# A change to a kernel

A Trainium2 kernel in Tile for eight cores. Each change is traced through the code before it is run; then its result is given, and at the end why.

## The inputs

From the reference program:

~~~python
kernel_name = 'mk_seq_preln_d1_jaxref_r4_bbffd6'
~~~

The reference program's inputs, by name, type and shape, before any split over the cores:

~~~text
L0_attn_hidden_states: bfloat16 [16, 1024, 256]
L0_attn_in_proj_w: bfloat16 [1024, 256]
L0_attn_conv_w: bfloat16 [512, 1, 4]
L0_attn_conv_b: bfloat16 [512]
L0_attn_x_proj_w: bfloat16 [192, 128]
L0_attn_dt_proj_w: bfloat16 [512, 16]
L0_attn_dt_proj_b: bfloat16 [512]
L0_attn_A_log: bfloat16 [512, 16]
L0_attn_Dskip: bfloat16 [512]
L0_attn_out_proj_w: bfloat16 [256, 512]
L0_ffn_w_gate: bfloat16 [704, 256]
L0_ffn_w_up: bfloat16 [704, 256]
L0_ffn_w_down: bfloat16 [256, 704]
~~~

## The kernel

This version passes the check below. Lines that stand in the diff are not repeated here, as marked.

~~~python
import concourse.bass as bass
import concourse.tile as tile
from concourse import mybir
ACT = mybir.ActivationFunctionType
ALU = mybir.AluOpType
AX = mybir.AxisListType
F32 = mybir.dt.float32
BF = mybir.dt.bfloat16
I16 = mybir.dt.int16
I32 = mybir.dt.int32
T = 512
NT = T // 128
NJ = T // 32
NC = 4
H, N, D, DM, FI = 4, 16, 128, 256, 704
EPS = 1e-5
GROUPS = [list(range(8))]
ALL8 = ("core_a", "core_b", "hbm")
def input_shard_spec():
    return {
        "L0_attn_hidden_states": (ALL8, None, None),
        "L0_ffn_w_gate": (ALL8, None),
        "L0_ffn_w_up": (ALL8, None),
        "L0_ffn_w_down": (ALL8, None),
    }
def kernel(tc, ins, outs):
    nc = tc.nc
    V, G, S, PE = nc.vector, nc.gpsimd, nc.scalar, nc.tensor
    hs = ins["L0_attn_hidden_states"]
    out = outs[0]
    with (
        tc.sbuf_pool(name="const", bufs=1) as cp,
        tc.sbuf_pool(name="wload", bufs=1) as wl,
# ... lines 34 to 51 stand in the diff
            return pmm.tile([128, 1024], BF, name="mm", tag="mm")
        def copy(dst, src):
            S.activation(dst, src, ACT.Copy)
        def load_x(c):
            b, q = divmod(c, 2)
            x = big.tile([128, NT, DM], BF, name="x", tag="x", bufs=3)
            nc.sync.dma_start(out=x[:], in_=hs[b, q * T:(q + 1) * T, :].rearrange("(a p) k -> p a k", p=128))
            return x
        x0 = load_x(0)
        win = sp.tile([128, 8, DM], BF, name="win", tag="s4", bufs=3)
        wsrc = ins["L0_attn_in_proj_w"][:, :].rearrange("(a p) k -> p a k", p=128)
        nc.sync.dma_start(out=win[:, 0:4], in_=wsrc[:, 0:4])
        cw = cp.tile([128, H, 4], BF, name="cw")
        nc.scalar.dma_start(out=cw[:], in_=ins["L0_attn_conv_w"][:, :, :].rearrange("(h p) o k -> p h (o k)", p=128))
        xw = cp.tile([96, 2, 128], BF, name="xw")
        nc.scalar.dma_start(out=xw[:], in_=ins["L0_attn_x_proj_w"][:, :].rearrange("(a p) k -> p a k", p=96))
        dtw = cp.tile([128, H, 16], BF, name="dtw")
        nc.scalar.dma_start(out=dtw[:], in_=ins["L0_attn_dt_proj_w"][:, :].rearrange("(h p) k -> p h k", p=128))
        alog = cp.tile([128, H, N], BF, name="alog")
        nc.scalar.dma_start(out=alog[:], in_=ins["L0_attn_A_log"][:, :].rearrange("(h p) k -> p h k", p=128))
        cb = cp.tile([128, H], BF, name="cb")
        dtb = cp.tile([128, H], BF, name="dtb")
        dsk = cp.tile([128, H], BF, name="dsk")
        with nc.allow_non_contiguous_dma(reason="small per-channel vectors"):
            nc.scalar.dma_start(out=cb[:], in_=ins["L0_attn_conv_b"][:].rearrange("(h p) -> p h", p=128))
            nc.scalar.dma_start(out=dtb[:], in_=ins["L0_attn_dt_proj_b"][:].rearrange("(h p) -> p h", p=128))
            nc.scalar.dma_start(out=dsk[:], in_=ins["L0_attn_Dskip"][:].rearrange("(h p) -> p h", p=128))
        nc.sync.dma_start(out=win[:, 4:8], in_=wsrc[:, 4:8])
        wo = sp.tile([128, 2, 1024], BF, name="wo", tag="cc", bufs=2)
        nc.sync.dma_start(out=wo[:, :, 0:512], in_=ins["L0_attn_out_proj_w"][:, :].rearrange("(a p) k -> p a k", p=128))
        wgu = wl.tile([88, 2, DM], BF, name="wgu")
        nc.sync.dma_start(out=wgu[:, 0, :], in_=ins["L0_ffn_w_gate"][:, :])
        nc.sync.dma_start(out=wgu[:, 1, :], in_=ins["L0_ffn_w_up"][:, :])
        wdn = wl.tile([128, 176], BF, name="wdn")
        nc.sync.dma_start(out=wdn[:], in_=ins["L0_ffn_w_down"][:, :].rearrange("m (s f) -> (m s) f", s=4))
        ident = cp.tile([128, 128], BF, name="ident")
        G.memset(ident[:], 0.0)
        G.affine_select(out=ident[:], in_=ident[:], compare_op=ALU.not_equal, fill=1.0,
# ... lines 90 to 102 stand in the diff
            inv = wl.tile([128, 16], F32, name="qinv")
            V.tensor_reduce(sc[0:p, 0:nb], x3, AX.X, ALU.max, apply_absolute_value=True)
            V.tensor_scalar(sc[0:p, 0:nb], sc[0:p, 0:nb], 1.0 / 6.0, 1e-12, ALU.mult, ALU.max)
            V.reciprocal(inv[0:p, 0:nb], sc[0:p, 0:nb])
            V.tensor_scalar(inv[0:p, 0:nb], inv[0:p, 0:nb], 1.0 - 2.0 ** -22, None, ALU.mult)
            v = wl.tile([128, 256], F32, name="qv")
            m = wl.tile([128, 256], F32, name="qm")
            vv, mm = v[0:p, 0:nb * 16], m[0:p, 0:nb * 16]
            v3 = vv.rearrange("p (b i) -> p b i", i=16)
            V.tensor_tensor(v3, x3, inv[0:p, 0:nb].unsqueeze(2).to_broadcast([p, nb, 16]), ALU.mult)
            V.tensor_scalar(mm.bitcast(I32), vv.bitcast(I32), 0x7F800000, None, ALU.bitwise_and)
            V.tensor_scalar(mm, mm, 1.0, 6291456.0, ALU.max, ALU.mult)
            V.tensor_tensor(vv, vv, mm, ALU.add)
            V.tensor_tensor(vv, vv, mm, ALU.subtract)
            if half:
                V.tensor_scalar(sc[0:p, 0:nb], sc[0:p, 0:nb], 0.5, None, ALU.mult)
            V.tensor_tensor(dst.rearrange("p (b i) -> p b i", i=16), v3,
                            sc[0:p, 0:nb].unsqueeze(2).to_broadcast([p, nb, 16]), ALU.mult)
        def quant_a(dst, src, nb, last):
            x3 = src.rearrange("p (b i) -> p b i", i=16)
            x4 = src.rearrange("p (b r j) -> p b r j", r=8, j=2)
            sc = wk.tile([128, 64], F32, name="asc", bufs=3)
            inv = wk.tile([128, 64], F32, name="ainv", bufs=3)
            sc2 = wk.tile([128, 64, 2], BF, name="asc2", bufs=3)
            inv2 = wk.tile([128, 64, 2], BF, name="ainv2", bufs=3)
            V.tensor_reduce(sc[:, 0:nb], x3, AX.X, ALU.max, apply_absolute_value=True)
            yield
            V.tensor_scalar(sc[:, 0:nb], sc[:, 0:nb], 1.0 / 6.0, 1e-12, ALU.mult, ALU.max)
            yield
            V.reciprocal(inv[:, 0:nb], sc[:, 0:nb])
            copy(sc2[:, 0:nb, :], sc[:, 0:nb].unsqueeze(2).to_broadcast([128, nb, 2]))
            yield
            V.tensor_copy(inv2[:, 0:nb, :], inv[:, 0:nb].unsqueeze(2).to_broadcast([128, nb, 2]))
            yield
            v = wk.tile([128, 1024], BF, name="av", bufs=2)
            m = wk.tile([128, 1024], BF, name="am", bufs=2)
            vv, mm = v[:, 0:nb * 16], m[:, 0:nb * 16]
            v4 = vv.rearrange("p (b r j) -> p b r j", r=8, j=2)
            V.tensor_tensor(v4, x4, inv2[:, 0:nb, :].unsqueeze(2).to_broadcast([128, nb, 8, 2]), ALU.mult)
            yield
            V.tensor_scalar(mm.bitcast(I16), vv.bitcast(I16), 0x7F80, None, ALU.bitwise_and)
            yield
            V.tensor_scalar(mm, mm, 1.0, 96.0, ALU.max, ALU.mult)
            yield
            V.tensor_tensor(vv, vv, mm, ALU.add)
            yield
            V.tensor_tensor(vv, vv, mm, ALU.subtract)
            yield
            E = V if last else G
            E.tensor_tensor(dst.rearrange("p (b r j) -> p b r j", r=8, j=2), v4,
                            sc2[:, 0:nb, :].unsqueeze(2).to_broadcast([128, nb, 8, 2]), ALU.mult)
            yield
        aneg = cp.tile([128, H * N], F32, name="aneg")
        wct = cp.tile([128, H, 4, 2, 128], BF, name="wct")
        wzt = cp.tile([128, H, 2, 128], BF, name="wzt")
        xwt = cp.tile([128, 192], BF, name="xwt")
        dtwt = cp.tile([16, H, 128], BF, name="dtwt")
        wot = cp.tile([128, H, 2, 128], BF, name="wot")
        dd = cp.tile([128, H, 128], BF, name="dd")
        def transposes(srcs, parts, dst):
            p = srcs[0].shape[0]
            ps = bank_bf()
            for i, s in enumerate(srcs):
                PE.transpose(ps[0:parts, i * p:(i + 1) * p], s, ident[0:p, 0:p])
            copy(dst, ps[0:parts, 0:len(srcs) * p])
        def prep_conv(h):
            ws = sp.tile([128, 8, DM], BF, name="ws", tag="sc", bufs=2)
            for k in range(4):
                V.tensor_scalar(ws[:, k, :], win[:, h, :], cw[:, h, k:k + 1], None, ALU.mult)
            transposes([ws[:, k, kb * 128:(kb + 1) * 128] for k in range(4) for kb in range(2)], 128,
                       wct[:, h].rearrange("p a b c -> p (a b c)"))
        def layernorm(src, dst):
            st = wk.tile([128, NT, 6], F32, name="lnst")
            mv = wk.tile([128, NT, 2], F32, name="lnmv")
            rs = wk.tile([128, NT], F32, name="lnrs")
            for i in range(NT):
                V.bn_stats(st[:, i, :], src(i))
                if i:
                    V.bn_aggr(mv[:, i - 1, :], st[:, i - 1, :])
                if i % 2:
                    yield
            V.bn_aggr(mv[:, NT - 1, :], st[:, NT - 1, :])
            yield
            V.tensor_scalar(rs[:], mv[:, :, 1], EPS, None, ALU.add)
            yield
            G.tensor_tensor(rs[:], rs[:], neghalf[:, 0:NT], ALU.pow)
            yield
            yield
            yield
            for i in range(NT):
                V.tensor_scalar(dst(i), src(i), mv[:, i, 0:1], rs[:, i:i + 1], ALU.subtract, ALU.mult)
                if i % 2:
                    yield
        xnt_of = {}
        fr = {}
        def g_front(c):
            first = c == 0
            x = x0 if first else load_x(c)
            xn = wk.tile([128, NT, DM], BF, name="xn", bufs=1)
            yield from layernorm(lambda i: x[:, i, :], lambda i: xn[:, i, :])
            if first:
                prep_conv(0)
            xnt = big.tile([128, 2, 3 + T], BF, name="xnt", tag="xnt", bufs=2)
            if c % 2 == 0:
                G.memset(xnt[:, :, 0:3], 0.0)
            else:
                G.tensor_copy(xnt[:, :, 0:3], xnt_of[c - 1][:, :, T:T + 3])
            yield from take(1)
            ps = bank_bf()
            for kb in range(2):
                for i in range(NT):
                    PE.transpose(ps[:, (kb * NT + i) * 128:(kb * NT + i + 1) * 128], xn[:, i, kb * 128:(kb + 1) * 128], ident[:])
            yield
            copy(xnt[:, :, 3:3 + T], ps[:].rearrange("p (a b) -> p a b", a=2))
# ... lines 217 to 344 stand in the diff
            h, n = divmod(r, N)
            return c, h, n
        def emit_cc(slot):
            c, h, n = where(slot * NG)
# ... lines 349 to 376 stand in the diff
            s4 = s4_of.pop(slot)
            if q == 0:
                copy(carry[b][:, h * N + n:h * N + n + NG], s4[:, :, T - 1])
            sc = sp.tile([128, NG, T], BF, name="sc", tag="sc", bufs=2)
            G.tensor_tensor(sc[:], s4[:], cc_of.pop(slot)[:], ALU.mult)
            sc_of[slot] = sc
        def emit_y(slot, k):
            c, h, n = where(slot * NG + k)
            if n == 0:
                y_of[c, h] = py.tile([128, T], F32, name="y")
# ... lines 387 to 396 stand in the diff
            last = c == NC - 1
            x2 = big.tile([128, NT, DM], F32, name="x2", tag="x2", bufs=1)
            for i2 in range(NT // 2):
                yield from take(1)
                ps = bank_f32([128, 2, DM])
                for a in range(2):
                    i = 2 * i2 + a
                    for h in range(H):
                        PE.matmul(ps[:, a, :], f["yz"][h][:, i * 128:(i + 1) * 128], wot[:, h].rearrange("p a b -> p (a b)"),
                                  start=(h == 0), stop=False)
                    PE.matmul(ps[:, a, :], ident[:], f["x"][:, i, :], start=False, stop=True)
                yield
                copy(x2[:, 2 * i2:2 * i2 + 2, :], ps[:])
                give(1)
            yield
            xn2 = wk.tile([128, NT, DM], BF, name="xn2", tag="xnq", bufs=2)
            yield from layernorm(lambda i: x2[:, i, :], lambda i: xn2[:, i, :])
            xq = wk.tile([128, NT, DM], BF, name="xq", tag="xnq", bufs=2)
            yield from quant_a(xq[:].rearrange("p a k -> p (a k)"), xn2[:].rearrange("p a k -> p (a k)"), 64, last)
            yield from take(1)
            ps = bank_bf()
            for kb in range(2):
                for i in range(NT):
                    PE.transpose(ps[:, (kb * NT + i) * 128:(kb * NT + i + 1) * 128], xq[:, i, kb * 128:(kb + 1) * 128], ident[:])
            yield
            xqt = big.tile([128, 2, T], BF, name="xqt", tag="xqt", bufs=1)
            copy(xqt[:].rearrange("p a b -> p (a b)"), ps[:])
            give(1)
            f["x2"], f["xqt"] = x2, xqt
            yield
        wall = cp.tile([128, 8, 608], BF, name="wall")
        def g_weights():
            mine = wl.tile([128, 608], BF, name="mine")
            G.memset(mine[:], 0.0)
            wq = wl.tile([88, 2, DM], BF, name="wq")
            for a in range(2):
                quant_w(wq[:, a, :], wgu[:, a, :], 16, 88, a == 0)
                yield
            wdq = wl.tile([128, 176], BF, name="wdq")
            quant_w(wdq[:], wdn[:], 11, 128, False)
            yield
            yield from take(1)
            ps = bank_bf()
            for a in range(2):
                for kb in range(2):
                    o = (a * 2 + kb) * 88
                    PE.transpose(ps[:, o:o + 88], wq[:, a, kb * 128:(kb + 1) * 128], ident[0:88, 0:88])
            yield
            copy(mine[:, 0:352], ps[:, 0:352])
            give(1)
            yield from take(1)
            ps = bank_bf()
            for fb in range(2):
                PE.transpose(ps[0:88, fb * 128:(fb + 1) * 128], wdq[:, fb * 88:(fb + 1) * 88], ident[:])
            yield
            copy(mine[0:88, 352:608].rearrange("p (s f m) -> p f s m", s=4, f=2),
                 ps[0:88, 0:256].rearrange("p (f m s) -> p f s m", f=2, s=4))
            give(1)
            yield
            yield
            with tc.collective(replica_groups=GROUPS, shared_outs=[wall[:]], sems=1) as cc:
                (recv,) = cc.sems
                inc = cc.remote_dma_broadcast_einops(wall[:], mine[:], remote_sem=recv, repeat="R p f -> S p R f")
                cc.wait_inc(recv, inc, acquire=[wall[:]])
            yield
        def g_ffn(c, i):
            f = fr[c]
            last = c == NC - 1
            b, q = divmod(c, 2)
            hh = wk.tile([128, 2, 352], BF, name="hh", bufs=2)
            def mm(half):
                gp = bank_f32([128, 4, 88])
                up = bank_f32([128, 4, 88])
                for a, ps in ((0, gp), (1, up)):
                    for kb in range(2):
                        o = (a * 2 + kb) * 88
                        PE.matmul(ps[:], f["xqt"][:, kb, i * 128:(i + 1) * 128], wall[:, half * 4:half * 4 + 4, o:o + 88],
                                  start=(kb == 0), stop=(kb == 1))
                return gp, up
            for half in range(2):
                yield from take(2)
                gp, up = mm(half)
                yield
                th = wk.tile([128, 352], F32, name="th", bufs=2)
                ub = wk.tile([128, 352], BF, name="ub", bufs=2)
                S.activation(th[:], gp[:].rearrange("p a b -> p (a b)"), ACT.Tanh)
                copy(ub[:], up[:].rearrange("p a b -> p (a b)"))
                yield
                sg = wk.tile([128, 352], BF, name="sg", bufs=2)
                V.scalar_tensor_tensor(sg[:], th[:], 1.0, gp[:].rearrange("p a b -> p (a b)"), ALU.add, ALU.mult)
                give(2)
                yield
                V.tensor_tensor(hh[:, half, :], sg[:], ub[:], ALU.mult)
            yield
            hq = wk.tile([128, FI], BF, name="hq", bufs=2)
            yield from quant_a(hq[:], hh[:].rearrange("p a b -> p (a b)"), 44, last)
            if not last:
                yield
            yield from take(1)
            ps = bank_bf()
            for k in range(8):
                PE.transpose(ps[0:88, k * 128:(k + 1) * 128], hq[:, k * 88:(k + 1) * 88], ident[:])
            yield
            hqt = wk.tile([88, 8, 128], BF, name="hqt", bufs=2)
            copy(hqt[:].rearrange("p a b -> p (a b)"), ps[0:88, :])
            give(1)
            yield
            yield from take(1)
            ps = bank_f32([128, 8, 32])
            for k in range(8):
                PE.matmul(ps[:], hqt[:, k, :], wall[0:88, :, 352 + k * 32:352 + (k + 1) * 32], start=(k == 0), stop=(k == 7))
            yield
            o = big.tile([128, DM], BF, name="o", tag="o", bufs=2)
            V.tensor_tensor(o[:], ps[:].rearrange("p a b -> p (a b)"), f["x2"][:, i, :], ALU.add)
            give(1)
            yield
            yield
            every = big.tile([128, 8, DM], BF, name="every", tag="every", bufs=2)
            with tc.collective(replica_groups=GROUPS, shared_outs=[every[:]], sems=1) as cc:
                (recv,) = cc.sems
                inc = cc.remote_dma_broadcast_einops(every[:], o[:], remote_sem=recv, repeat="R p f -> S p R f")
                cc.wait_inc(recv, inc, acquire=[every[:]])
            dst = out[:, :, :].rearrange("(r b) (q a p) k -> b q a p r k", b=2, q=2, p=128)[b, q]
            nc.sync.dma_start(out=dst[i], in_=every[:])
            yield
        def run(*gens):
            gens = list(gens)
            while gens:
                for g in list(gens):
                    if next(g, "end") == "end":
# ... lines 527 to 546 stand in the diff
                blocked = bool(ffn_wait) or any(t == "f" for t, _ in active)
# ... lines 548 to 598 stand in the diff
~~~

## The check

Each version is built for the chip and then run in the instruction-level simulator with its race detector on. The run must end, and the outputs must be finite and agree with the reference within bounds. A version can fail by a data race, a semaphore race, a deadlock, NaN or inf, wrong values, a read of memory that it has not written, or a refusal by the build. The simulator fills memory that was never written with NaN and refuses most reads of bytes that still belong to an earlier tile. Tile gives a tile its slot at its first write; tiles of one tag take their slots in the order in which the code first writes them, while other ready work may be reordered; a deadlock over slots is found when the kernel is built.

## Change 1, to the kernel above

~~~diff
--- before.py
+++ after.py
@@ -34,18 +34,19 @@
         tc.sbuf_pool(name="big", bufs=2) as big,
         tc.sbuf_pool(name="work", bufs=2) as wk,
         tc.sbuf_pool(name="ssm", bufs=2) as sp,
-        tc.psum_pool(name="pmm", bufs=4) as pmm,
-        tc.psum_pool(name="pb", bufs=3) as pb,
+        tc.psum_pool(name="pmm", bufs=3) as pmm,
+        tc.psum_pool(name="pb", bufs=2) as pb,
         tc.psum_pool(name="py", bufs=1) as py,
         tc.tile_pool(name="dram", bufs=2, space=bass.MemoryType.DRAM) as dp,
     ):
         live = [0]
         def take(k):
-            while live[0] + k > 4:
+            while live[0] + k > 3:
                 yield
             live[0] += k
         def give(k):
             live[0] -= k
+        NG = 4
         def bank_f32(shape):
             return pmm.tile(shape, F32, name="mmf", tag="mm")
         def bank_bf():
@@ -90,13 +91,13 @@
                         base=0, pattern=[[-1, 128]], channel_multiplier=1)
         neghalf = cp.tile([128, 8], F32, name="neghalf")
         G.memset(neghalf[:], -0.5)
-        m32 = cp.tile([128, 32], BF, name="m32")
-        G.memset(m32[:], 0.0)
-        for g in range(4):
-            G.affine_select(out=m32[:], in_=m32[:], compare_op=ALU.not_equal, fill=1.0,
-                            base=-32 * g, pattern=[[-1, 32]], channel_multiplier=1)
-        mask = cp.tile([128, 32, N], BF, name="mask")
-        G.tensor_copy(mask[:], m32[:].unsqueeze(2).to_broadcast([128, 32, N]))
+        zero = sp.tile([128, NG, T], BF, name="zero", tag="s4", bufs=3)
+        G.memset(zero[:], 0.0)
+        bd_d = [dp.tile([H, 32 * 8208], BF, name=f"bd_d{i}", bufs=1) for i in range(2)]
+        def zero_dram():
+            for t in bd_d:
+                for h in range(H):
+                    nc.scalar.dma_start(out=t[h, 0:32 * 8192].rearrange("(p f) -> p f", p=128), in_=zero[:].rearrange("p a b -> p (a b)"))
         def quant_w(dst, src, nb, p, half):
             x3 = src.rearrange("p (b i) -> p b i", i=16)
             sc = wl.tile([128, 16], F32, name="qsc")
@@ -217,128 +218,129 @@
             give(1)
             xnt_of[c] = xnt
             yield
-            xhs, zss, ccs, deltas, dus = [], [], [], [], []
-            for h in range(H):
-                if first and h:
-                    prep_conv(h)
-                if h % 2 == 0:
-                    yield from take(2)
+            xh = big.tile([128, H, T], BF, name="xh", tag="xh", bufs=2)
+            zs = big.tile([128, H, T], BF, name="zs", tag="zs", bufs=2)
+            delta = big.tile([128, H, T], BF, name="delta", tag="delta", bufs=2)
+            bt = big.tile([128, NJ * N], BF, name="bt", tag="bt", bufs=1)
+            bd = big.tile([128, NJ, 32, N], BF, name="bd", tag="bd", bufs=2)
+            dut = big.tile([128, NJ, 128], BF, name="dut", tag="dut", bufs=2)
+            f = fr[c] = dict(x=x, xh=xh, zs=zs, cc={}, delta=delta, bd=bd, dut=dut, yz=[])
+            bdd = bd_d[c % 2]
+            groups = [[0], [1, 2, 3]] if first else [[0, 1, 2, 3]]
+            for gi, grp in enumerate(groups):
+                lo, hi = grp[0], grp[-1] + 1
+                for h in grp:
+                    if first and h:
+                        prep_conv(h)
+                    yield from take(1)
+                    ps = bank_f32([128, 512])
+                    for k in range(4):
+                        for kb in range(2):
+                            PE.matmul(ps[:], wct[:, h, k, kb, :], xnt[:, kb, k:k + 512],
+                                      start=(k == 0 and kb == 0), stop=(k == 3 and kb == 1))
+                        if k == 1:
+                            yield
+                    yield
+                    S.activation(xh[:, h, :], ps[:], ACT.Identity, bias=cb[:, h:h + 1])
+                    give(1)
+                if first and gi == 0:
+                    transposes([xw[:, a, :] for a in range(2)], 128, xwt[:])
+                    transposes([dtw[:, h, :] for h in range(H)], 16, dtwt[:].rearrange("p a b -> p (a b)"))
+                if gi == len(groups) - 1:
+                    if first:
+                        transposes([win[:, 4 + h, kb * 128:(kb + 1) * 128] for h in range(H) for kb in range(2)], 128,
+                                   wzt[:].rearrange("p a b c -> p (a b c)"))
+                        transposes([wo[:, a, hh * 128:(hh + 1) * 128] for hh in range(H) for a in range(2)], 128,
+                                   wot[:].rearrange("p a b c -> p (a b c)"))
+                    for h in range(H):
+                        yield from take(1)
+                        ps = bank_f32([128, 512])
+                        for kb in range(2):
+                            PE.matmul(ps[:], wzt[:, h, kb, :], xnt[:, kb, 3:515], start=(kb == 0), stop=(kb == 1))
+                        yield
+                        copy(zs[:, h, :], ps[:])
+                        give(1)
+                    yield
+                S.activation(xh[:, lo:hi, :], xh[:, lo:hi, :], ACT.Silu)
+                if gi == len(groups) - 1:
+                    S.activation(zs[:], zs[:], ACT.Silu)
+                yield
+                yield from take(1)
                 ps = bank_f32([128, 512])
-                for k in range(4):
-                    for kb in range(2):
-                        PE.matmul(ps[:], wct[:, h, k, kb, :], xnt[:, kb, k:k + 512],
-                                  start=(k == 0 and kb == 0), stop=(k == 3 and kb == 1))
-                    if k == 1:
-                        yield
-                xh = big.tile([128, T], BF, name="xh", tag="xh", bufs=8)
-                xhs.append((xh, ps))
-                yield
-                if h % 2:
-                    for hh in (h - 1, h):
-                        S.activation(xhs[hh][0][:], xhs[hh][1][:], ACT.Silu, bias=cb[:, hh:hh + 1])
-                    give(2)
-                    yield
-            xhs = [a for a, _ in xhs]
-            if first:
-                transposes([win[:, 4 + h, kb * 128:(kb + 1) * 128] for h in range(H) for kb in range(2)], 128,
-                           wzt[:].rearrange("p a b c -> p (a b c)"))
-                transposes([xw[:, a, :] for a in range(2)], 128, xwt[:])
-                transposes([dtw[:, h, :] for h in range(H)], 16, dtwt[:].rearrange("p a b -> p (a b)"))
-                transposes([wo[:, a, hh * 128:(hh + 1) * 128] for hh in range(H) for a in range(2)], 128,
-                           wot[:].rearrange("p a b c -> p (a b c)"))
-            pss = []
-            for h in range(H):
-                if h % 2 == 0:
-                    yield from take(2)
-                ps = bank_f32([128, 512])
-                for kb in range(2):
-                    PE.matmul(ps[:], wzt[:, h, kb, :], xnt[:, kb, 3:515], start=(kb == 0), stop=(kb == 1))
-                pss.append(ps)
-                if h % 2:
-                    yield
-                    for hh in (h - 1, h):
-                        zs = big.tile([128, T], BF, name="zs", tag="zs", bufs=8)
-                        zss.append(zs)
-                        S.activation(zs[:], pss[hh][:], ACT.Silu)
-                    give(2)
-                    yield
-            bt = big.tile([128, NJ * N], BF, name="bt", tag="bt", bufs=1)
-            yield from take(1)
-            ps = bank_f32([128, 512])
-            for h in range(H):
-                for j in range(NJ):
-                    PE.matmul(ps[32 * h:32 * h + 32, j * N:(j + 1) * N], xhs[h][:, 32 * j:32 * j + 32],
-                              xwt[:, h * 48 + 16:h * 48 + 32], start=True, stop=True)
-                if h % 2:
-                    yield
-            copy(bt[:], ps[:, 0:NJ * N])
-            give(1)
-            yield
-            bds = [big.tile([128, 4, 32, N], BF, name="bd", tag="bd", bufs=8) for _ in range(4)]
-            def blockdiag(j2):
-                E = V if first else G
-                E.tensor_tensor(bds[j2 // 2][:, (j2 % 2) * 2:(j2 % 2) * 2 + 2],
-                                mask[:].unsqueeze(1).to_broadcast([128, 2, 32, N]),
-                                bt[:].rearrange("p (j n) -> p j n", n=N)[:, 2 * j2:2 * j2 + 2].unsqueeze(2).to_broadcast([128, 2, 32, N]),
-                                ALU.mult)
-            for hp in range(0, H, 2):
-                dtrs, pts = [], []
-                for h in (hp, hp + 1):
-                    yield from take(2)
-                    pd = bank_f32([128, 512])
-                    PE.matmul(pd[0:16, :], xwt[:, h * 48:h * 48 + 16], xhs[h][:], start=True, stop=True)
-                    pc = bank_f32([128, 512])
-                    PE.matmul(pc[0:16, :], xwt[:, h * 48 + 32:h * 48 + 48], xhs[h][:], start=True, stop=True)
-                    yield
-                    dtr = wk.tile([16, T], BF, name="dtr", bufs=2)
-                    copy(dtr[:], pd[0:16, :])
-                    cr = wk.tile([16, T], BF, name="cr", bufs=2)
-                    copy(cr[:], pc[0:16, :])
-                    give(2)
-                    c_d = dp.tile([16, T], BF, name="c_d", bufs=8)
-                    nc.sync.dma_start(out=c_d[:, :], in_=cr[:])
-                    ccs.append(c_d)
-                    dtrs.append(dtr)
-                    blockdiag(h * 2)
-                    yield
-                yield from take(2)
-                for h, dtr in zip((hp, hp + 1), dtrs):
-                    pt = bank_f32([128, 512])
-                    PE.matmul(pt[:], dtwt[:, h, :], dtr[:], start=True, stop=True)
-                    pts.append(pt)
-                blockdiag(hp * 2 + 1)
-                yield
-                for h, pt in zip((hp, hp + 1), pts):
-                    delta = big.tile([128, T], BF, name="delta", tag="delta", bufs=8)
-                    S.activation(delta[:], pt[:], ACT.Softplus, bias=dtb[:, h:h + 1])
-                    deltas.append(delta)
-                give(2)
-                yield
-                for h in (hp, hp + 1):
-                    du = wk.tile([128, T], BF, name="du", bufs=4)
-                    E = V if first else G
-                    E.tensor_tensor(du[:], deltas[h][:], xhs[h][:], ALU.mult)
-                    dus.append(du)
-                blockdiag(hp * 2 + 3)
-                yield
-            dut = big.tile([128, NJ, 128], BF, name="dut", tag="dut", bufs=2)
-            for half in range(2):
-                yield from take(1)
-                ps = bank_bf()
-                for h in range(H):
-                    for jj in range(8):
-                        j = half * 8 + jj
-                        PE.transpose(ps[32 * h:32 * h + 32, jj * 128:(jj + 1) * 128], dus[h][:, 32 * j:32 * j + 32], ident[:])
+                for h in grp:
+                    for j in range(NJ):
+                        PE.matmul(ps[32 * h:32 * h + 32, j * N:(j + 1) * N], xh[:, h, 32 * j:32 * j + 32],
+                                  xwt[:, h * 48 + 16:h * 48 + 32], start=True, stop=True)
                     if h % 2:
                         yield
-                copy(dut[:, half * 8:half * 8 + 8, :].rearrange("p a b -> p (a b)"), ps[:])
+                yield
+                for h in (grp if len(grp) == 3 else [None]):
+                    r = slice(32 * lo, 32 * hi) if h is None else slice(32 * h, 32 * h + 32)
+                    copy(bt[r, :], ps[r, 0:NJ * N])
                 give(1)
-                yield
-            fr[c] = dict(x=x, xh=xhs, zs=zss, cc=ccs, delta=deltas, bd=bds, dut=dut, yz=[])
-        carry = [cp.tile([128, H * N], BF, name=f"carry{b}") for b in range(2)]
-        NG = 4
-        NTILE = NC * H * N
-        LAE, LAF, LAC, LAY = 4, 2, 1, 2
+                for h in grp:
+                    nc.sync.dma_start(
+                        out=bdd[h, :].rearrange("(t x) -> t x", x=8208)[:, 0:8192].rearrange("t (j y) -> t j y", y=512)[:, :, 0:N],
+                        in_=bt[32 * h:32 * h + 32, :].rearrange("p (j n) -> p j n", n=N))
+                    nc.sync.dma_start(out=bd[32 * h:32 * h + 32, :, :, :].rearrange("p j t n -> p (j t n)"),
+                                      in_=bdd[h, 0:32 * 8192].rearrange("(t x) -> t x", x=8192))
+                yield
+                dus = {}
+                for hp in range(lo, hi, 2):
+                    hs2 = [h for h in (hp, hp + 1) if h < hi]
+                    dtcs, pts = [], []
+                    for h in hs2:
+                        yield from take(1)
+                        pd = bank_f32([128, 512])
+                        PE.matmul(pd[0:48, :], xwt[:, h * 48:h * 48 + 48], xh[:, h, :], start=True, stop=True)
+                        yield
+                        dtc = wk.tile([48, T], BF, name="dtc", bufs=2)
+                        copy(dtc[:], pd[0:48, :])
+                        give(1)
+                        c_d = dp.tile([16, T], BF, name="c_d", bufs=8)
+                        nc.sync.dma_start(out=c_d[:, :], in_=dtc[32:48, :])
+                        f["cc"][h] = c_d
+                        dtcs.append(dtc)
+                        yield
+                    yield from take(len(hs2))
+                    for h, dtc in zip(hs2, dtcs):
+                        pt = bank_f32([128, 512])
+                        PE.matmul(pt[:], dtwt[:, h, :], dtc[0:16, :], start=True, stop=True)
+                        pts.append(pt)
+                    yield
+                    for h, pt in zip(hs2, pts):
+                        S.activation(delta[:, h, :], pt[:], ACT.Softplus, bias=dtb[:, h:h + 1])
+                    give(len(hs2))
+                    yield
+                    for h in hs2:
+                        du = wk.tile([128, T], BF, name="du", bufs=4)
+                        E = V if first and gi == 0 else G
+                        E.tensor_tensor(du[:], delta[:, h, :], xh[:, h, :], ALU.mult)
+                        dus[h] = du
+                    yield
+                if not (first and gi == 0):
+                    yield
+                    yield
+                for half in range(2):
+                    yield from take(1)
+                    ps = bank_bf()
+                    for h in grp:
+                        for jj in range(8):
+                            j = half * 8 + jj
+                            PE.transpose(ps[32 * h:32 * h + 32, jj * 128:(jj + 1) * 128], dus[h][:, 32 * j:32 * j + 32], ident[:])
+                        if h % 2:
+                            yield
+                    yield
+                    for h in (grp if len(grp) == 3 else [None]):
+                        r = slice(32 * lo, 32 * hi) if h is None else slice(32 * h, 32 * h + 32)
+                        copy(dut[r, half * 8:half * 8 + 8, :].rearrange("p a b -> p (a b)"), ps[r, :])
+                    give(1)
+                    yield
+                if first and gi == 0:
+                    yield "go"
+        carry = [cp.tile([128, H * N], F32, name=f"carry{b}") for b in range(2)]
+        NP = NC * H * N // 2
+        LAE, LAF, LAC, LAY = 3, 1, 1, 2
         da_of, bp_of, cc_of, s4_of, sc_of, y_of = {}, {}, {}, {}, {}, {}
         def where(i):
             c, r = divmod(i, H * N)
@@ -349,28 +351,34 @@
             cc = sp.tile([128, NG, T], BF, name="cc", tag="cc", bufs=2)
             nc.sync.dma_start(out=cc[:], in_=fr[c]["cc"][h][n:n + NG, :].unsqueeze(0).to_broadcast([128, NG, T]))
             cc_of[slot] = cc
-        def emit_exp(i):
-            c, h, n = where(i)
-            da = sp.tile([128, T], F32, name="da", bufs=LAE + 2)
-            S.activation(da[:], fr[c]["delta"][h][:], ACT.Exp, scale=aneg[:, h * N + n:h * N + n + 1])
-            da_of[i] = da
-        def emit_fill(i):
-            c, h, n = where(i)
+        def emit_exp(p):
+            c, h, n = where(2 * p)
+            da = sp.tile([128, 2, T], F32, name="da", bufs=LAE + 1)
+            for k in range(2):
+                S.activation(da[:, k, :], fr[c]["delta"][:, h, :], ACT.Exp, scale=aneg[:, h * N + n + k:h * N + n + k + 1])
+            da_of[p] = da
+        def emit_fill(p):
+            c, h, n = where(2 * p)
             bd, dut = fr[c]["bd"], fr[c]["dut"]
-            bp = pb.tile([128, T], F32, name="bp")
+            bp = pb.tile([128, 2 * T], F32, name="bp")
             for j in range(NJ):
-                PE.matmul(bp[:, 32 * j:32 * j + 32], dut[32 * h:32 * h + 32, j, :], bd[j // 4][32 * h:32 * h + 32, j % 4, :, n],
+                PE.matmul(bp[:, 64 * j:64 * j + 64], dut[32 * h:32 * h + 32, j, :], bd[32 * h:32 * h + 32, j, :, n:n + 2],
                           start=True, stop=True)
-            bp_of[i] = bp
-        def emit_scan(i):
-            c, h, n = where(i)
+            bp_of[p] = bp
+        def emit_scan(p):
+            c, h, n = where(2 * p)
             b, q = divmod(c, 2)
-            slot, k = divmod(i, NG)
+            slot, k = divmod(2 * p, NG)
             if k == 0:
                 s4_of[slot] = sp.tile([128, NG, T], BF, name="s4", tag="s4", bufs=3)
             s4 = s4_of[slot]
-            hn = h * N + n
-            V.tensor_tensor_scan(s4[:, k, :], da_of.pop(i)[:], bp_of.pop(i)[:], 0.0 if q == 0 else carry[b][:, hn:hn + 1], ALU.mult, ALU.add)
+            da, bp = da_of[p], bp_of[p]
+            for kk in range(2):
+                hn = h * N + n + kk
+                V.tensor_tensor_scan(s4[:, k + kk, :], da[:, kk, :], bp[:].rearrange("p (t k) -> p k t", k=2)[:, kk],
+                                     0.0 if q == 0 else carry[b][:, hn:hn + 1], ALU.mult, ALU.add)
+                if kk == 0:
+                    yield
         def emit_prod(slot):
             c, h, n = where(slot * NG)
             b, q = divmod(c, 2)
@@ -387,10 +395,10 @@
             y = y_of[c, h]
             PE.matmul(y[:], ident[:], sc_of[slot][:, k, :], start=(n == 0), stop=False)
             if n == N - 1:
-                PE.matmul(y[:], dd[:, h, :], fr[c]["xh"][h][:], start=False, stop=True)
+                PE.matmul(y[:], dd[:, h, :], fr[c]["xh"][:, h, :], start=False, stop=True)
         def emit_yz(c, h):
-            yz = big.tile([128, T], BF, name="yz", tag="yz", bufs=5)
-            V.tensor_tensor(yz[:], y_of.pop((c, h))[:], fr[c]["zs"][h][:], ALU.mult)
+            yz = big.tile([128, T], BF, name="yz", tag="yz", bufs=4)
+            V.tensor_tensor(yz[:], y_of.pop((c, h))[:], fr[c]["zs"][:, h, :], ALU.mult)
             fr[c]["yz"].append(yz)
         def g_back(c):
             f = fr[c]
@@ -527,20 +535,23 @@
                         gens.remove(g)
         ET = mybir.EngineType
         with tc.manual_schedule(engines={ET.PE, ET.Activation, ET.DVE, ET.Pool}):
-            run(g_front(0))
+            zero_dram()
+            front = g_front(0)
+            while next(front) != "go":
+                pass
             S.activation(aneg[:], alog[:].rearrange("p h n -> p (h n)"), ACT.Exp)
             V.tensor_scalar(aneg[:], aneg[:], -1.0, None, ALU.mult)
             for h in range(H):
                 V.tensor_scalar(dd[:, h, :], ident[:], dsk[:, h:h + 1], None, ALU.mult)
             for s_ in range(LAC):
                 emit_cc(s_)
-            for i in range(LAE):
-                emit_exp(i)
-            for i in range(LAF):
-                emit_fill(i)
-            PER = H * N
-            active, ffn_wait, later = [("w", g_weights())], [], []
-            front = None
+            for p in range(LAE):
+                emit_exp(p)
+            for p in range(LAF):
+                emit_fill(p)
+            PER = H * N // 2
+            SL = NG // 2
+            active, ffn_wait = [("w", g_weights())], []
             def side(reps):
                 if ffn_wait and sum(1 for t, _ in active if t == "f") < 2:
                     active.append(("f", g_ffn(*ffn_wait.pop(0))))
@@ -548,51 +559,54 @@
                 for a in list(active):
                     if a[0] == "b" and blocked:
                         continue
-                    for _ in range(2 if a[0] == "b" else reps):
+                    for _ in range(reps):
                         if a in active and next(a[1], "end") == "end":
                             active.remove(a)
-            for i in range(NTILE + LAY * NG + 1):
-                c, pos = divmod(i, PER)
-                if pos == 0 and c + 1 < NC:
+            def step_front(k):
+                nonlocal front
+                for _ in range(k):
+                    if front is not None and next(front, "end") == "end":
+                        front = None
+            for p in range(NP + LAY * SL + 1):
+                c, pos = divmod(p, PER)
+                if pos == 0 and 0 < c + 1 < NC and c > 0:
                     front = g_front(c + 1)
-                while pos >= PER - LAE - 4 and front is not None:
-                    if next(front, "end") == "end":
-                        front = None
-                    else:
+                if c == 0 and front is None and 1 not in xnt_of and pos >= 10:
+                    front = g_front(1)
+                limit = PER - LAE - 2 if (c > 0 or pos > PER // 2) else 3
+                while front is not None and (pos >= PER - LAE - 2 or (c == 0 and 3 <= pos < 10)):
+                    step_front(1)
+                    side(1)
+                if p < NP:
+                    if p % SL == 0 and p // SL + LAC < NP // SL:
+                        emit_cc(p // SL + LAC)
+                    if p + LAF < NP:
+                        emit_fill(p + LAF)
+                    if p + LAE < NP:
+                        emit_exp(p + LAE)
+                    for _ in emit_scan(p):
+                        step_front(1)
                         side(1)
-                if i < NTILE:
-                    if i % NG == 0 and i // NG + LAC < NTILE // NG:
-                        emit_cc(i // NG + LAC)
-                    if i + LAE < NTILE:
-                        emit_exp(i + LAE)
-                    if i + LAF < NTILE:
-                        emit_fill(i + LAF)
-                    emit_scan(i)
-                for fn in later:
-                    fn()
-                later = []
-                ys, yk = divmod(i - LAY * NG, NG)
-                if 0 <= ys < NTILE // NG:
+                ys, yk = divmod(2 * (p - LAY * SL), NG)
+                done = None
+                if 0 <= ys < NP // SL:
                     emit_y(ys, yk)
+                    emit_y(ys, yk + 1)
                     yc, yh, yn = where(ys * NG + yk)
-                    if yn == N - 1:
-                        def fin(yc=yc, yh=yh):
-                            emit_yz(yc, yh)
-                            if yh == H - 1:
-                                def seq(yc=yc):
-                                    yield
-                                    yield from g_back(yc)
-                                    ffn_wait.extend((yc, t) for t in range(NT))
-                                active.append(("b", seq()))
-                        later.append(fin)
-                if i < NTILE and i % NG == NG - 1:
-                    emit_prod(i // NG)
-                if front is not None and pos >= 4:
-                    if next(front, "end") == "end":
-                        front = None
-                side(1 + i % 2)
-            while active or ffn_wait or later:
-                for fn in later:
-                    fn()
-                later = []
+                    if yn == N - 2:
+                        done = (yc, yh)
+                if p < NP and p % SL == SL - 1:
+                    emit_prod(p // SL)
+                step_front(1)
+                side(2)
+                if done is not None:
+                    yc, yh = done
+                    emit_yz(yc, yh)
+                    if yh == H - 1:
+                        def seq(yc=yc):
+                            yield
+                            yield from g_back(yc)
+                            ffn_wait.extend((yc, t) for t in range(NT))
+                        active.append(("b", seq()))
+            while active or ffn_wait:
                 side(1)
~~~

### Trace

1. Hunks in order.
 - Pools: `pmm` goes 4 to 3 and `pb` 3 to 2, `take` limits to 3, and `NG` moves up.
 - Constants: `m32` and `mask` go. `zero` (tag `s4`), two DRAM tiles `bd_d0`/`bd_d1` and `zero_dram` come.
 - Front: `xh`, `zs`, `delta`, `bd` become one tile per chunk (bufs 2). Heads run in groups, `[0]` then `[1,2,3]` for chunk 0. `bd` comes by DMA through DRAM, and `dtc` replaces `dtr`/`cr`. `carry` becomes F32.
 - Emitters work on pairs: `da` is [128,2,T] with 4 buffers, `bp` is [128,1024], and the scan is a generator.
 - `yz` goes from 5 buffers to 4.
 - The main loop runs over 128 pairs, and chunk 0's front is suspended at "go".

2. PSUM space. `pmm` has 3 tiles of 2 KiB. `bp` is 1024 fp32 = 4 KiB = 2 banks, times 2. `py` has 1. 3+4+1 = 8 banks, exactly full.

3. SBUF space per partition, in bytes, with padding to 32.
 - const: 26400, including `wct` 8192, `wall` 9728 and `carry` 512.
 - wload: 6144.
 - ssm: s4 12288, cc 8192, sc 8192, da 16384; 45056 in all.
 - big: x 6144, xnt 4160, xh/zs/delta 24576, bt 512, bd 32768, dut 8192, x2 4096, xqt 2048, yz 4096, o 1024, every 8192; 95808 in all.
 - work: 39232, with `dtc` 2048 and `du` 4096.

 The sum is 212640. The Trainium skill's SBUF page gives about 208 KiB usable. It fits with about 200 bytes left. The earlier version sums to 212448, so the growth is 192.

4. The DRAM diagonal. `zero` holds 4*512 = 2048 values on 128 partitions, 262144 in all, equal to `0:32*8192`. The diagonal write lands at t*8208 + j*512 + n. The read views t*8192 + j*512 + t'*16 + n, and for t'=t the two are equal. For t=31, j=15, n=15 the address is 254448+7680+15 = 262143, inside the zeroed range. So every byte read was written, off-diagonals are 0, and chunk c+2 overwrites the same diagonal only. No element is named twice. Could read pass write? Both are accesses to one Tile DRAM tile, so the read is made to wait on the write, and chunk c+2's write on chunk c's read.

5. The pair fill. `bd[32h:32h+32, j, :, n:n+2]` streams (t', k), 64 columns into `bp[:, 64*j:64*j+64]`. j=7 ends at column 511 and j=8 starts bank two, so no matmul straddles a bank. The scan's `"p (t k) -> p k t"` reads 64j+2t'+k, which is time 32j+t' of state n+k. The skill's advanced page allows reading several PSUM banks in one instruction. The output is 2-D and the moving operand 3-D with equal 64 elements. No printed line shows a builder test on that, so a small doubt remains.

6. Different row tiles in one bank. Pair 7 (h=0) and pair 8 (h=1) use different `pb` slots. Pair 6 and pair 8 may share one, but pair 6's scan reads come between. `dut` and `bt` use column tiles with K=128, all in different quadrants, and the reads come after.

7. Grouped copies. Group [0] reads `r`=0:32. Group [1,2,3] copies 32 partitions at a time from 32, 64 and 96. The full group copies 0:128. Quadrant 0 of group 1's `ps` is never written and never read. For `hp` in range(1,4,2), `hs2` is [1,2] and then [3], and `take`/`give` match. `dtc[0:16]` is dt and `dtc[32:48]` is C, from x_proj columns 0..15 and 32..47.

8. Chunk 0 timing. At "go" head 0 has delta, dut, bd and `cc[0]`. Exps of pairs 0..2 need h=0 only. The first use of h=1 is `emit_exp(8)` at p=5, `emit_cc(4)` at p=6 and `emit_fill(8)` at p=7. The `while ... 3 <= pos < 10` drains the front at p=3. Everything exists under its name by then.

9. Tag `s4` with `win` still live. Order of first writes: win, zero, s4_0 (p=0), s4_1 (p=2), s4_2 (p=4). At p=2 four front steps have passed; `prep_conv(3)` comes at step 5 and still reads `win` on V after this scan. If s4_1 needed win's slot, V would wait on itself. But `zero` is read only by the eight DMAs at the start, and s4_0 is read for the last time by `emit_prod(0)` at p=1. Slots come from whatever is free at first write, so s4_1 has one. By p=4 `win` is done too.

10. Tags `cc` and `sc`. `wo` holds one `cc` slot until the front at p=3. cc_0 takes the other, and cc_1 follows prod(0) at p=1. cc_2 (p=2) waits for the `wo` transposes, which depend on no cc tile. In `sc` the order is ws0, ws1, ws2, sc_0 (p=1), ws3 (p=2), sc_1 (p=3). ws3 takes ws2's slot after its transposes, and sc_1 takes ws3's. sc_2 at p=5 comes after `emit_y` of slot 0 at p=4 and p=5.

11. Two-buffer front tiles. `g_front(c+2)` starts at pos 0 of c+1 and steps twice per pair. Layernorm takes 9 yields, and the first `xh` write is near step 14, pos 6. Chunk c's last read of `xh`, the `dd` matmul, is emitted at pos 3 and `emit_yz` with it. So xh, zs, delta, bd and dut all have their last readers emitted first. `da` lives p..p+3 in 4 slots; `bp` lives p and p+1 in 2.

12. `yz` with 4 buffers. `yz(c+1,0)` is written at pos 11 and needs `g_back(c)`'s output matmuls emitted. That back is queued at pos 3 and reads all yz within three steps, unless `blocked`. For c=0 nothing blocks. g_back(0) ends near pos 13 of chunk 1. Four `g_ffn` of about 25 steps, two at a time, at three steps per pair, plus bank waits, end about pos 31 of chunk 1 to pos 3 of chunk 2. g_back(1) then starts near pos 3 to 5, before 11. The cycle repeats with the same period, so the margin is several pairs. `x2` and `xqt` stay guarded by `blocked`.

13. Banks: `transposes` allocates outside `take`, but each copy is emitted at once and at most one bank of g_weights is live beside it. Tail: p runs to 132, ys reaches 63, and yk is 0 or 2 with `yn == N-2` marking the last pair. Values: the extra bf16 rounding before Silu is of the size already present elsewhere, and `carry` in F32 is no worse.

14. Weighing. No certain fault was met. Possible ones are a slot deadlock around `yz` or `s4`, the shape check in the fill, and the headroom of about 200 bytes. The riskiest new access is the full read of `bdd[h, 0:32 * 8192]`, closed by `zero_dram` covering that same range. The forecast is a pass.

Verdict before the run: it passes the check (chance of passing: 72 in 100).

### Result

The version passed the check.

## Why change 1 passed

A near version deadlocked:

~~~text
concourse.bass_interp.DeadlockException: Deadlock detected!
Tile da_5145 (needed by I-5146, InstActivation from kernel.py::358) is waiting for a slot of tag 'da' (without tag= or offset=, a tile's tag is its name) of pool 'ssm' (bufs=4); all of that tag's slots are held by da_4995, da_5036, da_5071, da_5112.
Tile yz_5091 (needed by I-5092, InstTensorTensor from kernel.py::401) is waiting for a slot of tag 'yz' (without tag= or offset=, a tile's tag is its name) of pool 'big' (bufs=4); all of that tag's slots are held by yz_3752, yz_4126, yz_4486, yz_4781.
[cut]
~~~

From that version to this one:

~~~diff
--- before.py
+++ after.py
@@ -599,5 +599,5 @@
                     emit_prod(p // SL)
                 step_front(1)
-                side(1)
+                side(2)
                 if done is not None:
                     yc, yh = done
~~~

The easiest place to break is tag `yz`, with `bufs=4`. A chunk fills all four slots. The next chunk's first product, at pos 11, needs `g_back` of the earlier chunk to have written its output matmuls. While ffn work remains, `if a[0] == "b" and blocked: continue` holds `g_back` back.

What keeps it right is `side(2)`. With the `side(1)` inside `for _ in emit_scan(p)`, each generator moves three steps per pair. `g_back` has about 25 steps, starts after pos 3 and ends near pos 12. Four `g_ffn`, two at a time, need about 50 more, so they end near pos 30. The next `g_back` then reads its `yz` before pos 11.

The near version moves two steps per pair. `g_back` ends near pos 16 and the ffn work near pos 41 of a 32-pair chunk, about pos 9 of the next, before bank waits and the three steps `g_back` needs. Its message shows `yz_5091` waiting on four held `yz`, likely the previous chunk's. Scans queue behind that product on the vector engine, so `da_5145` finds all four `da` slots held.

The rule is in the message: a tile waits until its tag has a free slot. The manual schedule listing DVE and PE likely keeps the matmuls behind.

On a chip. No chip run of this version is shown, and a pass in the simulator leaves that open.

The trace in hindsight. The forecast was right. Step 12 decided it: it used three steps per pair, placed the end of the ffn work near pos 31 to pos 3, and compared that with the write at pos 11. The near version shows that this rate is what the margin rests on.

The result settles the three doubts of step 14 for the simulator: no slot deadlock in `yz` or `s4`, no refusal of the fill's 2-D output against its 3-D moving operand, and the SBUF sum fits.

To carry over. When a tag's slots are freed only by work that a generator writes later, count the generator's steps per loop trip against the trip that needs the slot; here one step fewer per pair deadlocks.
